# A change to a kernel

A Trainium2 kernel in raw Bass. Each change is traced through the code before it is run; then its result is given, and at the end why.

## The inputs

From the reference program:

~~~python
kernel_name = 'mk_gnn_preln_d1_gnn_r32_a49891'
_drawn_inputs = setup_inputs
def setup_inputs(seed: int=0):
    np.random.seed(seed)
    _w = jnp.asarray
    def _rec_inputs():
        import jax
        import jax.numpy as jnp
        _gk = jax.random.key(seed)
        x = -0.0006008 + 1.001 * jax.random.normal(jax.random.fold_in(_gk, 1), (3125, 256), jnp.float32)
        src = jax.random.randint(jax.random.fold_in(_gk, 2), (50000,), 0, 3125, jnp.int32)
        dst = jnp.minimum((3125 * jax.random.uniform(jax.random.fold_in(_gk, 3), (50000,)) ** 2.0).astype(jnp.int32), 99999)
        _o = jnp.argsort(dst, stable=True)
        src = src[_o]
        dst = dst[_o]
        return (x, src, dst)
    x, src, dst = _rec_inputs()
    def _L0_gnn_setup():
        import jax, jax.numpy as jnp
        import numpy as np
        N_NODES = 10000
        N_EDGES = 10000
        IN_CH = 256
        LATENT = 128
        OUT_CH = 256
        def _glorot(key, fan_in, fan_out):
            s = jnp.sqrt(2.0 / (fan_in + fan_out)).astype(jnp.float32)
            return jax.random.normal(key, (fan_in, fan_out), dtype=jnp.float32) * s
        def _sage_conv(x, src, dst, Wl, Wr, b):
            n = x.shape[0]
            agg = jax.ops.segment_sum(x[src], dst, num_segments=n)
            deg = jax.ops.segment_sum(jnp.ones_like(dst, dtype=x.dtype), dst, num_segments=n)
            mean = agg / jnp.maximum(deg, 1.0)[:, None]
            return mean @ Wl + x @ Wr + b
        key = jax.random.key(seed)
        ks = jax.random.split(key, 16)
        x = jax.random.normal(ks[0], (N_NODES, IN_CH), dtype=jnp.float32)
        edge_index = jax.random.randint(ks[1], (2, N_EDGES), 0, N_NODES, dtype=jnp.int64)
        dims = [(IN_CH, 2 * LATENT), (2 * LATENT, LATENT), (LATENT, 2 * LATENT), (2 * LATENT, OUT_CH)]
        params = {}
        for i, (fi, fo) in enumerate(dims, start=1):
            params[f'Wl{i}'] = _glorot(ks[2 + 3 * (i - 1)], fi, fo)
            params[f'Wr{i}'] = _glorot(ks[3 + 3 * (i - 1)], fi, fo)
            params[f'b{i}'] = jnp.zeros((fo,), dtype=jnp.float32)
        return {'x': x, 'edge_index': edge_index, **params}
    _L0_gnn_all = _L0_gnn_setup()
    _L0_gnn_in = {k: v for k, v in _L0_gnn_all.items() if k in ('Wl1', 'Wr1', 'b1', 'Wl2', 'Wr2', 'b2', 'Wl3', 'Wr3', 'b3', 'Wl4', 'Wr4', 'b4')}
    del _L0_gnn_all
    return {'x': x, 'src': src, 'dst': dst, 'L0_gnn_Wl1': _L0_gnn_in['Wl1'], 'L0_gnn_Wr1': _L0_gnn_in['Wr1'], 'L0_gnn_b1': _L0_gnn_in['b1'], 'L0_gnn_Wl2': _L0_gnn_in['Wl2'], 'L0_gnn_Wr2': _L0_gnn_in['Wr2'], 'L0_gnn_b2': _L0_gnn_in['b2'], 'L0_gnn_Wl3': _L0_gnn_in['Wl3'], 'L0_gnn_Wr3': _L0_gnn_in['Wr3'], 'L0_gnn_b3': _L0_gnn_in['b3'], 'L0_gnn_Wl4': _L0_gnn_in['Wl4'], 'L0_gnn_Wr4': _L0_gnn_in['Wr4'], 'L0_gnn_b4': _L0_gnn_in['b4']}
def setup_inputs(seed=0):
    import zlib
    import numpy as np
    out = dict(_drawn_inputs(seed))
    spreads = {'L0_gnn_b1': (0.0, 0.1),
     'L0_gnn_b2': (0.0, 0.1),
     'L0_gnn_b3': (0.0, 0.1),
     'L0_gnn_b4': (0.0, 0.1)}
    factors = {}
    for name, (base, spread) in spreads.items():
        noise = np.random.default_rng([zlib.crc32(name.encode()), seed]).standard_normal(out[name].shape)
        drawn = base * np.exp(spread * noise) if base else spread * noise
        out[name] = jnp.asarray(drawn.astype(out[name].dtype))
    for name, factor in factors.items():
        out[name] = (out[name] * factor).astype(out[name].dtype)
    return out
~~~

## The kernel

This version passes the check below. Parts that the changes do not touch are left out, as marked.

~~~python
import concourse.bass as bass
from concourse import mybir
from contextlib import ExitStack, contextmanager
class Order:
    def __init__(self, engine, semaphore):
        self.engine, self.semaphore, self.count, self.before = engine, semaphore, 0, 0
    def after(self, instruction):
        instruction.then_inc(self.semaphore, 1)
        self.count += 1
        self.engine.wait_ge(self.semaphore, self.before + self.count)
    @contextmanager
    def rounds(self, done_rounds, per_round, n_rounds):
        start = self.count
        self.before, self.count = done_rounds * per_round + start, 0
        yield
# ... lines 16 to 22 stand in the diff
    E = src.shape[0]
    F2 = Wl2.shape[1]
    NT = -(-N // P)
    TAIL = N - (NT - 1) * P
    TPC = 4
    CH = TPC * P
    NFULL = (NT - 1) // TPC
    NCH = NFULL + 1
    assert NFULL * TPC == NT - 1 and 0 < TAIL <= P
    ET = -(-E // P)
    EG = -(-ET // P)
    WIN = 8
    PAIRS = -(-N // (2 * WIN))
    NWIN = 2 * PAIRS
    WPC = CH // WIN
    WTAIL = NWIN - NFULL * WPC
    KEYS = WIN * NT
    NPAD = NWIN * WIN
    PAD_DST = NPAD - 1
    assert PAD_DST >= N
    WCOLS = 4
    WP = NWIN // WCOLS
    assert WP * WCOLS == NWIN and WP <= P
    RING = 6
    BATCH = 4
    STEPS = ([21, 11, 9, 8, 7, 6, 6, 6] + [5] * 8 + [4] * 8 + [3] * 104 + [2] * NWIN)[:NWIN]
    def pairs_of(c):
        return list(range(c * WPC // 2, min((c + 1) * WPC // 2, PAIRS)))
    def steps_of(pairs):
        return sum(STEPS[2 * w] + STEPS[2 * w + 1] for w in pairs)
    ORDER = [NFULL - 1, NFULL] + list(range(NFULL - 2, -1, -1))
    assert NCH % 2 == 1 and NCH >= 5
    DUE = {-1: ORDER[0:1], 0: ORDER[1:3], **{q: [ORDER[q + 1]] for q in range(2, NCH - 2)}}
    FILLS = {q: [w for c in DUE.get(q, []) for w in pairs_of(c)] for q in range(-1, NCH)}
    spread = pairs_of(ORDER[-1])
    even = sum(steps_of(FILLS[q] + spread * (q == 0)) for q in range(0, NCH)) / (NCH - 2)
    for q in [0] + list(range(2, NCH - 2)):
        more = []
        while steps_of(FILLS[q] + more + spread[-1:]) <= even:
            more.insert(0, spread.pop())
        FILLS[q] += more
    FILLS[NCH - 2] = spread
    DUE[NCH - 2] = [ORDER[-1]]
    FILL = [w for q in range(-1, NCH) for w in FILLS[q]]
# ... lines 67 to 72 stand in the diff
        at = HOT_AT[w // 2] + STEPS[w - 1] * (w % 2)
        if not RUNS or RUNS[-1][2] != STEPS[w] or RUNS[-1][0] + RUNS[-1][1] != w:
            RUNS.append([w, 0, STEPS[w], at])
        RUNS[-1][1] += 1
    TRAILING = 0.1
    def script(q):
        events, left, total = [], list(FILLS[q]), steps_of(FILLS[q])
        for k in range(NT):
            if q >= 0:
                events.append(("sum", k))
            while left and total - steps_of(left) < total * (1 - TRAILING) * (k + 1) / NT:
                events.append(("window", left.pop(0)))
            if k == NT - 1:
                events.append(("summed", k))
# ... lines 87 to 91 left out
    TCOLS = (ET + max(STEPS) + BATCH + 1) // 2 * 2
    H0_SCALE = 2048.0
    FP16_ROOM = 32768.0
    EPS = 1e-5
    FAR = 1024.0
    ctx = ExitStack()
    with ctx:
        def sb(name, shape, dt):
            return ctx.enter_context(nc.sbuf_tensor(name, shape, dt))
        def pb(name, shape, dt):
            return ctx.enter_context(nc.psum_tensor(name, shape, dt))
        def sem(name):
            return ctx.enter_context(nc.semaphore(name))
        counts = sb("counts", [P, NT, NPAD], f16)
# ... lines 106 to 120 stand in the diff
        b4rows = late[:, 2 * D + 2 * F2:2 * D + 2 * F2 + D]
        plan = sb("plan", [1, NWIN, 2], i32)
        heavy = sb("heavy", [1, NCH], i32)
        W14 = sb("W14", [P, 2, 2, D], f32)
        Wl2_sb = sb("Wl2_sb", [P, 2, F2], f32)
        aggT = sb("aggT", [P, 2, CH], f32)
        selfT = sb("selfT", [P, 2, CH], f32)
        newT = sb("newT", [P, 2, CH], f32)
        partsT = sb("partsT", [P, 2, CH], f16)
# ... lines 130 to 137 stand in the diff
        stats = sb("stats", [P, TPC, 6], f32)
        moments = sb("moments", [P, TPC, 2], f32)
        rstd = sb("rstd", [P, NCH, TPC], f32)
# ... lines 141 to 148 stand in the diff
            def take(*shape):
                size = 1
                for n in shape:
                    size *= n
                r = next(r for r in room if r[1] + size <= r[2])
                at = counts[:, r[0], :].bitcast(f32)[:, r[1]:r[1] + size]
                r[1] += size
                if len(shape) == 2:
                    at = at.rearrange("p (a b) -> p a b", a=shape[0])
                if len(shape) == 3:
                    at = at.rearrange("p (a b c) -> p a b c", a=shape[0], b=shape[1])
                return at
            return take
        XROWS = NCH
        x_in = [region(0, ORDER[2] * CH, [c])(TPC, D) for c in range(NCH)]
        lasting = region(CH, ORDER[2] * CH, range(XROWS, XROWS + 8))
        scratch = taker([[k, (ORDER[2] * CH if k < XROWS + 8 else 0) // 2, NPAD // 2] for k in range(NT)])
        meets = scratch(WCOLS * EG * P // 2).bitcast(f16).rearrange("p (h t) -> p h t", h=WCOLS)
        meets_b = scratch(WCOLS * EG * P // 2).bitcast(f16).rearrange("p (h t) -> p h t", h=WCOLS)
        picked = scratch(WCOLS * EG * P // 2).bitcast(f16).rearrange("p (h t) -> p h t", h=WCOLS)
        step_number = scratch(NSTEPS)
        step_win_key = scratch(NSTEPS)
        step_tile = scratch(NSTEPS)
        chosen = [scratch(NSTEPS) for _ in range(EG)]
        src_rows = scratch(EG, P).bitcast(i32)
        dst_rows = scratch(EG, P).bitcast(i32)
        tile_rows = scratch(EG, P).bitcast(i32)
        within_rows = scratch(EG, P).bitcast(i32)
        dst_f = scratch(EG, P)
        tile_f = scratch(EG, P)
        within_f = scratch(EG, P)
        key_f = scratch(EG, P)
        tile_up = scratch(EG * P // 2).bitcast(f16)
        tile_down = scratch(EG * P // 2).bitcast(f16)
        span = scratch(2, EG)
        win_first = scratch(WCOLS)
        win_last = scratch(WCOLS)
        lo_far = scratch(WCOLS)
        lo = scratch(WCOLS)
        hi = scratch(WCOLS)
        tile_number = scratch(EG)
# ... lines 190 to 195 stand in the diff
        more_tiles = planning(NWIN)
        rounds_i = more_tiles.bitcast(i32)
        rounds_f = planning(NWIN)
        heavy_up = planning(NWIN)
        steps_row = planning(NWIN)
        place_up = planning(NWIN)
        heavy_f = planning(NCH)
        wsq1 = [lasting(2, D) for _ in range(2)]
        wsq2 = [lasting(2, F2) for _ in range(2)]
        wsq3 = [lasting(D) for _ in range(2)]
        norm1 = [lasting(D) for _ in range(2)]
        norm2 = [lasting(F2) for _ in range(2)]
        norm3 = [lasting(D) for _ in range(2)]
        bound = lasting(D)
        bound_b = lasting(D)
        sq_row = lasting(D)
        rownorm = lasting(4)
        tops = lasting(3)
        window_ps = pb("window_ps", [P, 2, 512], f32)
        degree_ps = pb("degree_ps", [P, 512], f32)
        agg_ps = pb("agg_ps", [P, 2, 512], f32)
        lin_ps = pb("lin_ps", [P, 2, 512], f32)
        turn_ps = pb("turn_ps", [P, 2 * TPC, P], f16)
        rdeg_d = nc.dram_tensor("rdeg_d", [1, NCH * CH], f32, kind="Internal").ap()
        hT_d = [nc.dram_tensor(f"hT{i}_d", [P, 2, NCH * CH], f32, kind="Internal").ap() for i in range(4)]
        H_d = [None] + [nc.dram_tensor(f"H{i}_d", [P, NT, 2 * w], f16, kind="Internal").ap()
# ... lines 222 to 254 left out
        hot_made = sem("hot_made")
        hot_used = sem("hot_used")
# ... lines 257 to 279 left out
        turned = [sem(f"turned_{i}") for i in L]
        turn_copied = [sem(f"turn_copied_{i}") for i in L]
        H_stored = [sem(f"H_stored_{i}") for i in L]
        narrow_done = sem("narrow_done")
        summed = sem("summed")
        H_loaded = [sem(f"H_loaded_{i}") for i in range(NCH)]
        x4_loaded = sem("x4_loaded")
        x4_biased = sem("x4_biased")
        out_made = sem("out_made")
        out_stored = sem("out_stored")
        AGG = [0, 2, 1, 1, 2]
        SELF = [0, 2, 2, 1, 2]
        NEW = [0, 2, 1, 2, 2]
        TURNS = [0, 1, 1, 2, 0]
# ... lines 294 to 300 stand in the diff
        LAST = (TAIL, 1)
        def newH_flat(width):
            return newH[:, :, :, :].rearrange("p t h f -> p (t h f)")[:, 0:TPC * width].rearrange(
                "p (t w) -> p t w", t=TPC)
        def chunk_at(q):
            return ORDER[q] if isinstance(q, int) else q * -1 + NFULL
        def size_of(c):
            return LAST if isinstance(c, int) and c == NFULL else FULL
        def both(q, full, last):
            return full * q - (full - last if not isinstance(q, int) or q > 1 else 0)
        def over_places(eng, do):
            do(1, 1)
            do(2, 0)
            with eng.Fori(1, NCH // 2) as i:
                do(2 * i + 1, 1)
                do(2 * i + 2, 0)
        def chunk_cols(c, n):
            return bass.ds(c * CH, n)
# ... lines 319 to 323 left out
        def _(sp):
# ... lines 325 to 362 left out
            small(bT[:, 0:2], b1.rearrange("(k p) -> p k", p=P), True)
            small(bT[:, 2:3], b2.rearrange("(k p) -> p k", p=P), True)
            small(bT[:, 3:5], b3.rearrange("(k p) -> p k", p=P), True)
            for i, b in enumerate((b1, b2, b3)):
                small(bias_rows[i][:, 0:b.shape[0]],
                      b.rearrange("(o n) -> o n", o=1).broadcast_to([P, b.shape[0]]))
            assert nw == NW
            for c in range(NCH):
                store_h0T(c)
            for l in (1, 2, 3, 4):
# ... lines 373 to 378 left out
                def load_rdeg(q):
                    c = chunk_at(q)
                    n, t = size_of(c)
                    sp.dma_start(rdeg[:, 0:n], rdeg_d[0:1, chunk_cols(c, n)].broadcast_to([P, n])
# ... lines 383 to 394 left out
                def store_H(q):
# ... lines 396 to 398 left out
                    sp.dma_start(H_d[l][:, bass.ds(c * TPC, t), :], newH_flat(2 * F2 * TURNS[l])[:, 0:t, :]
                                 ).then_inc(H_stored[l], 16)
                def store_out(q):
# ... lines 402 to 404 left out
                    o = newT[:, :, :].rearrange("p a b -> p (a b)").rearrange("p (t f) -> p t f", t=TPC)
# ... lines 406 to 417 left out
                def after(q, last=False):
                    sp.wait_ge(lin_done[l], both(q + 1, LIN[l], 1 if l == 4 else LIN[l]))
                    if not last:
# ... lines 421 to 424 left out
                    if l < 4:
                        store_new(q)
                        if l == 1 and not last:
                            store_rdeg(q + 1)
                        store_H(q)
                    else:
                        store_out(q)
                        if not last:
# ... lines 433 to 440 left out
                if l == 2:
# ... lines 442 to 444 left out
                    sp.dma_start(b4rows, b4.rearrange("(o n) -> o n", o=1).broadcast_to([P, D])
# ... lines 446 to 456 left out
                if l < 4:
# ... lines 458 to 460 left out
                    for c in ORDER[:-1]:
                        a, b = c * TPC, c * TPC + size_of(c)[1]
                        sp.dma_start(H_to[:, a:b, :], H_d[l][:, a:b, :]).then_inc(H_loaded[c], 16)
                after(NCH - 1, last=True)
                if l < 4:
                    sp.wait_ge(H_stored[l], 16 * NCH)
                    a = ORDER[-1] * TPC
                    sp.dma_start(H_to[:, a:a + TPC, :], H_d[l][:, a:a + TPC, :]).then_inc(H_loaded[ORDER[-1]], 16)
            sp.wait_ge(out_stored, 16 * NCH)
        @block.gpsimd
        def _(pool):
            order = Order(pool, pool_order)
            nc.gpsimd.memset(src_rows[:, EG - 1, :], 0).then_inc(pads_set, 1)
            nc.gpsimd.memset(dst_rows[:, EG - 1, :], PAD_DST).then_inc(pads_set, 1)
            order.after(nc.gpsimd.memset(ident32[:, :], 0.0))
            nc.gpsimd.affine_select(out=ident32[:, :], in_=ident32[:, :], compare_op=ALU.not_equal,
                                    fill=1.0, base=0, pattern=[[-1, P]], channel_multiplier=1
                                    ).then_inc(consts_made, 1)
            made = 1
            assert made == CONSTS_TURN
            def numbers(ap, pattern, base=0, rows=0):
                nonlocal made
                made += 1
                nc.gpsimd.iota(ap, pattern=pattern, base=base, channel_multiplier=rows,
                               allow_small_or_imprecise_dtypes=True).then_inc(consts_made, 1)
            def fill(ap, value):
                nonlocal made
                made += 1
                nc.gpsimd.memset(ap, value).then_inc(consts_made, 1)
            fill(eps[:, :], EPS)
            numbers(win_first, [[WIN * WP, WCOLS]], rows=WIN)
            numbers(win_last, [[WIN * WP, WCOLS]], base=WIN - 1, rows=WIN)
            numbers(tile_up, [[1, EG * P]], base=1)
            numbers(tile_down, [[-1, EG * P]], base=int(FAR))
            numbers(tile_number, [[P, EG]], rows=1)
            assert made == CONSTS_RANGE
            for w, n, k, at in RUNS:
                cols = slice(at, at + n * k)
                numbers(step_number[:, cols], [[0, n], [1, k]])
                numbers(step_win_key[:, cols], [[-KEYS, n], [0, k]], base=-KEYS * w)
                numbers(steps_row[:, w:w + n], [[0, n]], base=k)
# ... lines 502 to 509 stand in the diff
            fill(ones16[:, :], 1.0)
            fill(ones32, 1.0)
            fill(unscale[:, 0:1], 1.0 / H0_SCALE)
            pool.wait_ge(consts_made, made)
            made += 1
            nc.gpsimd.tensor_copy(ident16[:, :], ident32[:, :]).then_inc(consts_made, 1)
            assert made == CONSTS, (made, CONSTS)
            pool.wait_ge(late_loaded, LATE)
            def bias_x(q):
                n, t = size_of(chunk_at(q))
                pool.wait_ge(x4_loaded, 16 * (q + 1))
                for i in range(t):
                    q = P if n == CH else n
                    nc.gpsimd.tensor_tensor(x4[0:q, i, :], x4[0:q, i, :], b4rows[0:q, :], ALU.add
# ... lines 524 to 528 left out
        def heavy_group(q):
            return (hots_after(q) // RING + 1) % 2
        def heavy_windows(eng, c, regs, do):
# ... lines 532 to 534 left out
            with eng.If(n_heavy > 0):
                with eng.Fori(0, n_heavy) as i:
                    w = (c * WPC + i).with_bounds(min_val=0, max_val=NWIN - 1)
                    eng.load(regs[1:3], plan[0:1, bass.ds(w, 1), :])
                    do(w, eng.snap(regs[1], min_val=0, max_val=ET + max(STEPS)),
                       eng.snap(regs[2], min_val=1, max_val=ET))
        @block.vector
        def _(dve):
# ... lines 543 to 553 left out
            v.scalar_tensor_tensor(out=key_f, in0=dst_f, scalar=float(NT), in1=tile_f, op0=ALU.mult,
                                   op1=ALU.add).then_inc(edge_rows_ready, 1)
            def h0_moments(c):
                n, t = size_of(c)
                dve.wait_ge(x_loaded[c], 16)
                for i in range(t):
                    order.after(v.bn_stats(stats[:, i, :], x_in[c][:, i, :])) if i == t - 1 else v.bn_stats(
                        stats[:, i, :], x_in[c][:, i, :])
                if c > 0:
                    dve.wait_ge(root_made, c)
                for i in range(t):
                    v.bn_aggr(moments[:, i, :], stats[:, i, :]).then_inc(moments_made, 1)
            def h0_shift(c):
                n, t = size_of(c)
                dve.wait_ge(root_made, c + 1)
                order.after(v.reciprocal(rstd[:, c, 0:t], rstd[:, c, 0:t]))
                v.scalar_tensor_tensor(out=shift[:, c, 0:t], in0=moments[:, 0:t, 0], scalar=-1.0,
                                       in1=rstd[:, c, 0:t], op0=ALU.mult, op1=ALU.mult).then_inc(shift_made, 1)
            def h0_rest(c):
                n, t = size_of(c)
                dve.wait_ge(h0_high, c + 1)
                tiles = slice(c * TPC, c * TPC + t)
# ... lines 576 to 584 left out
            v.tensor_copy(edge_key, window_ps[:, 0, 0:TCOLS]).then_inc(edge_tables, 1)
            v.tensor_copy(edge_src, window_ps[:, 1, 0:TCOLS]).then_inc(edge_tables, 1)
            dve.wait_ge(spans_turned, 1)
            dve.wait_ge(consts_made, CONSTS_RANGE)
# ... lines 589 to 598 left out
            order.after(v.tensor_tensor(meets[tiles], meets_b[tiles], tile_down[0:WP, 0:ET].unsqueeze(1).broadcast_to(
# ... lines 600 to 606 left out
            v.tensor_copy(lo_row, degree_ps[:, 0:NWIN]).then_inc(lo_copied, 1)
            dve.wait_ge(lo_copied, 1)
            dve.wait_ge(consts_made, CONSTS)
            for w, n, k, at in RUNS:
                cols = slice(at, at + n * k)
                ins = v.tensor_tensor(step_tile[:, cols].rearrange("p (n k) -> p n k", k=k),
                                      lo_row[:, w:w + n].unsqueeze(2).broadcast_to([P, n, k]),
                                      step_number[:, cols].rearrange("p (n k) -> p n k", k=k), ALU.add)
            order.after(ins)
            for g in range(EG):
                ins = v.tensor_scalar(chosen[g], step_tile, tile_number[:, g:g + 1], None, ALU.is_equal)
            ins.then_inc(steps_chosen, 1)
            order.after(v.tensor_tensor(picked[tiles], meets_b[tiles], tile_up[0:WP, 0:ET].unsqueeze(1).broadcast_to(
                [WP, WCOLS, ET]), ALU.mult))
            v.tensor_reduce(out=hi[0:WP, :], in_=picked[tiles], axis=AX.X, op=ALU.max).then_inc(ranges_found, 1)
            def plan_heavy():
                dve.wait_ge(ranges_turned, 2)
                order.after(v.tensor_tensor(more_tiles, degree_ps[:, 0:NWIN], lo_row, ALU.subtract))
                order.after(v.tensor_tensor(more_tiles, more_tiles, steps_row, ALU.subtract))
                v.tensor_tensor(plan[0:1, :, 0], lo_row[0:1, :], steps_row[0:1, :], ALU.add).then_inc(plan_made, 1)
                order.after(v.tensor_scalar(rounds_f, more_tiles, float(BATCH - 1), float(BATCH), ALU.add, ALU.max))
# ... lines 628 to 635 left out
                order.after(v.tensor_single_scalar(rounds_i[0:1, :], rounds_i[0:1, :], BATCH.bit_length() - 1,
# ... lines 637 to 641 left out
            for a in range(2):
                dve.wait_ge(steps_turned, a + 1)
                for at in range(0, NSTEPS, 512):
                    n = min(512, NSTEPS - at)
                    ps = (agg_ps, window_ps)[a][:, at // 512, 0:n]
                    if a == 0:
                        ins = v.tensor_copy(step_src[:, at:at + n], ps)
                    else:
                        ins = v.tensor_tensor(step_key[:, at:at + n], ps, step_win_key[:, at:at + n], ALU.add)
# ... lines 651 to 683 left out
            def bound_h3():
# ... lines 685 to 687 left out
                order.after(v.tensor_scalar(bound, bound, rownorm[:, 3:4], None, ALU.mult))
                with_bias(D, 2)
                order.after(v.tensor_reduce(out=tops[:, 2:3], in_=bound, axis=AX.X, op=ALU.max))
                order.after(v.tensor_scalar(tops, tops, 1e-30, 1.0 / FP16_ROOM, ALU.max, ALU.mult))
                order.after(v.reciprocal(tops, tops))
                order.after(v.tensor_single_scalar(scale[:, :].bitcast(i32), tops.bitcast(i32), 0x7F800000,
                                                   ALU.bitwise_and))
                v.reciprocal(unscale[:, 1:4], scale[:, :]).then_inc(scales_made, 1)
            regs = [dve.alloc_register(f"dve_plan{i}") for i in range(3)]
            batches = dve.alloc_register("dve_batches")
            dve.reg_mov(batches, 0)
            def window(w):
                for at in range(HOT_AT[w], HOT_AT[w] + steps_of([w])):
                    group = at // RING
# ... lines 702 to 714 stand in the diff
                done = hots_after(q)
                dve.wait_ge(hot_used, done)
                def rounds(w, first, n):
                    with dve.Fori(0, n) as r:
# ... lines 719 to 729 stand in the diff
                for c in DUE[q]:
                    heavy_windows(dve, c, regs, rounds)
                dve.wait_ge(batch_used, dve.snap(batches, min_val=0, max_val=NWIN * ET) + 1)
            def scale_agg(l, q, bank):
                n, t = size_of(chunk_at(q))
                if l > 1:
                    dve.wait_ge(rdeg_loaded[l], 16 * (q + 1))
                if not isinstance(q, int) or q > 0:
                    dve.wait_ge(lin_done[l], both(q, LIN[l], 1 if l == 4 else LIN[l]))
                for h in range(AGG[l]):
                    dve.wait_ge(agg_done[l], AGG[l] * q + h + 1)
                    v.scalar_tensor_tensor(out=aggT[:, h, 0:n], in0=(agg_ps, window_ps)[bank][:, h, 0:n],
                                           scalar=unscale[:, l - 1:l], in1=rdeg[:, 0:n], op0=ALU.mult,
                                           op1=ALU.mult).then_inc(agg_scaled[l], 1)
            def low_part(l, q, h):
                n, t = size_of(chunk_at(q))
                dve.wait_ge(high_done[l], TURNS[l] * q + h + 1)
                v.scalar_tensor_tensor(out=partsT[:, 1, 0:n], in0=(lin_ps if l == 1 else newT)[:, h, 0:n],
                                       scalar=scale[:, l - 1:l], in1=partsT[:, 0, 0:n], op0=ALU.mult,
# ... lines 749 to 800 left out
            def add_out(q):
                n, t = size_of(chunk_at(q))
                dve.wait_ge(x4_biased, both(q + 1, TPC, 1))
# ... lines 804 to 806 left out
                o = newT[:, :, :].rearrange("p a b -> p (a b)").rearrange("p (t f) -> p t f", t=TPC)
                for g, (at, k) in enumerate(((0, 2), (2, 2)) if n == CH else ((0, 1),)):
                    dve.wait_ge(lin_done[4], both(q, 2, 1) + g + 1)
                    v.tensor_tensor(o[0:rows_, at:at + k, :],
                                    lin_ps[0:rows_, g, 0:k * D].rearrange("p (t f) -> p t f", t=k),
                                    x4[0:rows_, at:at + k, :], ALU.add).then_inc(out_made, 1)
# ... lines 813 to 830 left out
        def _(act):
# ... lines 832 to 834 left out
            def h0_root(c):
                n, t = size_of(c)
                act.wait_ge(moments_made, TPC * c + t)
                a.activation(rstd[:, c, 0:t], moments[:, 0:t, 1], ACT.Sqrt, bias=eps[:, 0:1]).then_inc(root_made, 1)
            def h0_relu(c):
                n, t = size_of(c)
                act.wait_ge(shift_made, c + 1)
                for i in range(t):
                    a.activation(x_in[c][:, i, :], x_in[c][:, i, :], ACT.Relu, bias=shift[:, c, i:i + 1],
                                 scale=rstd[:, c, i:i + 1]).then_inc(h0_made, 1)
                act.wait_ge(h0_made, TPC * c + t)
                a.activation(H[:, c * TPC:c * TPC + t, 0, :], x_in[c][:, 0:t, :], ACT.Copy, scale=H0_SCALE
# ... lines 847 to 849 left out
                act.wait_ge(h0_turned, 2 * c + 2)
                if c > 0:
                    act.wait_ge(hT_stored[0], 16 * c)
                a.activation(newT[:, 1, 0:t * P], lin_ps[:, 1, 0:t * P], ACT.Copy).then_inc(h0T_copied, 1)
            def norms(i):
                into, width = ((norm1, D), (norm2, F2), (norm3, D))[i]
                act.wait_ge(squares_summed, i + 1)
                for j in range(2):
                    ins = a.activation(into[j], lin_ps[:, i % 2, j * width:(j + 1) * width], ACT.Sqrt)
                ins.then_inc(norms_made, 1)
            def root_row(i):
                act.wait_ge(rows_summed, i + 1)
                a.activation(rownorm[:, 2 * i + 1:2 * i + 2], rownorm[:, 2 * i:2 * i + 1], ACT.Sqrt
                             ).then_inc(rows_rooted, 1)
# ... lines 864 to 870 stand in the diff
            act.reg_mov(done_heavy, 0)
            def heavy_of(q):
# ... lines 873 to 879 stand in the diff
                    heavy_windows(act, c, regs, store)
            def relu(l, q):
                n, t = size_of(chunk_at(q))
                bias = {1: 0, 2: 2, 3: 3}[l]
                if not isinstance(q, int) or q > 0:
                    act.wait_ge(hT_stored[l], 16 * q)
                    act.wait_ge(low_done[l], TURNS[l] * q)
                for h in range(NEW[l]):
                    if l == 2:
                        act.wait_ge(summed, q + 1)
                        source = newT[:, 1, 0:n]
                    else:
                        act.wait_ge(lin_done[l], NEW[l] * q + h + 1)
                        source = lin_ps[:, h, 0:n]
                    a.activation(newT[:, h, 0:n], source, ACT.Relu, bias=bT[:, bias + h:bias + h + 1]
                                 ).then_inc(relu_done[l], 1)
            def high_part(l, q, h):
# ... lines 897 to 903 left out
                a.activation(partsT[:, 0, 0:n], (lin_ps if l == 1 else newT)[:, h, 0:n], ACT.Copy,
                             scale=scale[:, l - 1:l]).then_inc(high_done[l], 1)
# ... lines 906 to 911 left out
            act.wait_ge(step_tables, 2 * -(-NSTEPS // 512))
# ... lines 913 to 951 left out
        def _(pe):
# ... lines 953 to 955 left out
            for a in range(2):
                for g in range(EG):
                    last = m(lin_ps[:, a, g * P:(g + 1) * P], span[:, a, g:g + 1].broadcast_to([P, P]), ident32[:, :],
                             start=True, stop=True)
            last.then_inc(spans_turned, 1)
            for a, rows_ in enumerate((within_f, key_f)):
                pe.wait_ge(edge_rows_ready, a + 1)
                for g in range(EG):
                    last = nc.tensor.transpose(window_ps[:, 1 - a, g * P:(g + 1) * P], rows_[:, g, :], ident32[:, :])
                last.then_inc(edges_turned, 1)
            def turn_range(column):
                for h in range(WCOLS):
                    last = m(degree_ps[:, h * WP:(h + 1) * WP], column[0:WP, h:h + 1].broadcast_to([WP, P]),
                             ident32[0:WP, 0:WP], start=True, stop=True)
                last.then_inc(ranges_turned, 1)
            pe.wait_ge(ranges_found, 1)
            turn_range(lo)
            def h0_turn(c):
                n, t = size_of(c)
                pe.wait_ge(h0_made, TPC * c + t)
                if c > 0:
                    pe.wait_ge(h0T_copied, 2 * c)
                for f in range(2):
                    for i in range(t):
                        last = nc.tensor.transpose(lin_ps[:, f, i * P:(i + 1) * P],
                                                   x_in[c][:, i, f * P:(f + 1) * P], ident32[:, :])
                    last.then_inc(h0_turned, 1)
            pe.wait_ge(steps_chosen, 1)
            pe.wait_ge(edge_tables, 2)
            for a, rows_ in enumerate((within_f, key_f)):
                for at in range(0, NSTEPS, 512):
                    n = min(512, NSTEPS - at)
                    for g in range(EG):
                        last = m((agg_ps, window_ps)[a][:, at // 512, 0:n], rows_[:, g, :], chosen[g][:, at:at + n],
                                 start=(g == 0), stop=(g == EG - 1))
                last.then_inc(steps_turned, 1)
# ... lines 992 to 995 left out
            pe.wait_ge(consts_made, CONSTS)
            def squares(i):
# ... lines 998 to 1003 left out
                for j in range(2):
                    for k in range(halves):
                        last = m(lin_ps[:, i % 2, j * width:(j + 1) * width], ones32,
                                 sq[j][:, k, :] if halves == 2 else sq[j], start=(k == 0), stop=(k == halves - 1))
                last.then_inc(squares_summed, 1)
            def open_window(bank):
                m(window_ps[:, bank, 2 * KEYS:2 * KEYS + 2], ones16[:, :], ones16[:, 0:2], start=True, stop=False)
            def close_window(bank, done):
                m(window_ps[:, bank, 2 * KEYS:2 * KEYS + 2], ones16[:, :], ones16[:, 0:2], start=False,
                  stop=True).then_inc(done, 1)
            def window(w):
                at = FILL_AT[w]
                if at >= 2:
                    pe.wait_ge(window_stored, at - 1)
                open_window(at % 2)
# ... lines 1019 to 1026 stand in the diff
            batches = pe.alloc_register("pe_batches")
            done_heavy = pe.alloc_register("pe_heavy")
            pe.reg_mov(batches, 0)
            pe.reg_mov(done_heavy, 0)
            pe.sem_inc(batch_used, 1)
            pe.sem_inc(heavy_stored, 1)
            def heavy_of(q):
                if not DUE.get(q):
                    return
                pe.wait_ge(window_stored, filled_after(q))
# ... lines 1037 to 1048 stand in the diff
                    close_window(0, heavy_counted)
                    pe.reg_add(done_heavy, done_heavy, 1)
                for c in DUE[q]:
                    heavy_windows(pe, c, regs, add)
                pe.wait_ge(heavy_stored, pe.snap(done_heavy, min_val=0, max_val=NWIN) + 1)
            def lin(l, q):
                n, t = size_of(chunk_at(q))
                pe.wait_ge(agg_scaled[l], AGG[l] * (q + 1))
                pe.wait_ge(self_loaded[l], 16 * (q + 1))
                if l == 4:
                    if not isinstance(q, int) or q > 0:
                        pe.wait_ge(out_made, both(q, 2, 1))
                    for g in range(2 if n == CH else 1):
                        for i in range(2 if n == CH else 1):
                            rows_ = P if n == CH else n
# ... lines 1064 to 1066 left out
                            for j, (h, w) in enumerate(ops):
                                last = m(lin_ps[0:rows_, g, i * D:(i + 1) * D], h, w, start=(j == 0),
                                         stop=(j == len(ops) - 1))
                        last.then_inc(lin_done[4], 1)
# ... lines 1071 to 1073 left out
                for h in range(1 if l == 2 else 2):
                    cols = slice(h * P, (h + 1) * P)
                    if l == 1:
                        ops = [(W14[:, 0, k, cols], aggT[:, k, 0:n]) for k in range(2)]
                        ops += [(W14[:, 1, k, cols], selfT[:, k, 0:n]) for k in range(2)]
                    elif l == 2:
                        ops = [(Wr2_sb[:, k, :], selfT[:, k, 0:n]) for k in range(2)]
                    else:
                        ops = [(W3[:, 0, cols], aggT[:, 0, 0:n]), (W3[:, 1, cols], selfT[:, 0, 0:n])]
                    for i, (w, r) in enumerate(ops):
                        last = m(lin_ps[:, h, 0:n], w, r, start=(i == 0), stop=(i == len(ops) - 1))
                    last.then_inc(lin_done[l], 1)
            def narrow(q):
                n, t = size_of(chunk_at(q))
                pe.wait_ge(relu_done[1], 2 * (q + 1))
                for k in range(2):
                    last = m(lin_ps[:, 0, 0:n], Wl2_sb[:, k, :], newT[:, k, 0:n], start=(k == 0), stop=(k == 1))
                last.then_inc(narrow_done, 1)
            def turn(l, q, h):
# ... lines 1093 to 1097 left out
                for i in range(t):
                    for part in range(2):
                        last = nc.tensor.transpose(turn_ps[0:rows_, 2 * i + part, :],
                                                   partsT[:, part, i * P:i * P + rows_], ident16[:, :])
                last.then_inc(turned[l], 1)
            def add_sources(l, q, bank, k, first, final):
# ... lines 1104 to 1106 left out
                for h in range(AGG[l]):
                    for part in range(2):
                        last = m((agg_ps, window_ps)[bank][:, h, 0:n], H_of[:, k, part, h * P:(h + 1) * P],
                                 counts[:, k, chunk_cols(c, n)], start=first and part == 0,
                                 stop=final and part == 1)
                    if final:
                        last.then_inc(agg_done[l], 1)
            def add_degrees(q, k):
                c = chunk_at(q)
                n, t = size_of(c)
                last = m(degree_ps[:, 0:n], ones16[:, :], counts[:, k, chunk_cols(c, n)], start=(k == 0),
                         stop=(k == NT - 1))
                if k == NT - 1:
                    last.then_inc(degree_done, 1)
            pe.wait_ge(step_tables, 2 * -(-NSTEPS // 512))
# ... lines 1122 to 1128 left out
            for q in range(NCH):
# ... lines 1130 to 1133 left out
                for kind, k in script(q):
# ... lines 1135 to 1138 left out
                    for d in range(2 * k, min(2 * k + 2, NT)):
                        add_degrees(q, d)
                    add_sources(1, q, 0, k, k == 0, k == NT - 1)
# ... lines 1142 to 1153 left out
            for l in (2, 3, 4):
# ... lines 1155 to 1160 left out
                def place(q, bank):
# ... lines 1162 to 1164 left out
                    for k in range(NT):
                        add_sources(l, q, bank, k, k == 0, k == NT - 1)
# ... lines 1167 to 1169 left out
                tiles = [(c, k) for c in ORDER for k in range(c * TPC, min((c + 1) * TPC, NT))]
                for i, (c, k) in enumerate(tiles):
                    pe.wait_ge(H_loaded[c], 16 * (l - 1))
                    add_sources(l, 0, 0, k, i == 0, i == NT - 1)
# ... lines 1174 to 1180 left out
def kernel(**inputs):
# ... lines 1182 to 1191 left out
    args.append(nc.dram_tensor("out_0_dram", inputs['x'].shape, _mybir.dt.float32, kind="ExternalOutput").ap())
# ... lines 1193 to 1195 left out
~~~

## The check

Each version is built for the chip and then run in the instruction-level simulator with its race detector on. The run must end, and the outputs must be finite and agree with the reference within bounds. A version can fail by a data race, a semaphore race, a deadlock, NaN or inf, wrong values, a read of memory that it has not written, or a refusal by the build. The simulator fills memory that was never written with NaN and refuses most reads of bytes that still belong to an earlier tile.

## Change 1, to the kernel above

~~~diff
--- before.py
+++ after.py
@@ -16,7 +16,7 @@
         assert self.count == per_round, (self.count, per_round)
         self.before, self.count = 0, start + per_round * n_rounds
 def sage_stack_kernel(nc, x, src, dst, Wl1, Wr1, b1, Wl2, Wr2, b2, Wl3, Wr3, b3, Wl4, Wr4, b4, out):
-    f32, f16, i32 = mybir.dt.float32, mybir.dt.float16, mybir.dt.int32
+    f32, f16, bf16, i32 = mybir.dt.float32, mybir.dt.float16, mybir.dt.bfloat16, mybir.dt.int32
     ALU, ACT, AX = mybir.AluOpType, mybir.ActivationFunctionType, mybir.AxisListType
     P = 128
     N, D = x.shape
@@ -67,6 +67,7 @@
     FILL_AT = {w: i for i, w in enumerate(FILL)}
     HOT_AT = {w: steps_of(FILL[:FILL_AT[w]]) for w in FILL}
     NSTEPS = -(-sum(STEPS) // RING) * RING
+    assert KEYS <= 256 and P <= KEYS
     assert NSTEPS <= 1024
     RUNS = []
     for w in (2 * pair + half for pair in FILL for half in range(2)):
@@ -106,15 +107,15 @@
         H = sb("H", [P, NT, 2, D], f16)
         Hn = H[:, :, :, :].rearrange("p t h f -> p (t h f)")[:, 0:NT * 2 * F2].rearrange(
             "p (t h f) -> p t h f", t=NT, h=2)
-        sizes = [2 * P * RING, RING * KEYS, P * RING, TCOLS, NSTEPS, 2 * TCOLS, 2 * NSTEPS]
+        sizes = [2 * P * RING, 2 * KEYS * RING, KEYS * RING, TCOLS, NSTEPS, 2 * TCOLS, NSTEPS]
         early = sb("early", [P, sum(sizes)], f16)
         place = [sum(sizes[:i]) for i in range(len(sizes) + 1)]
         part = [early[:, place[i]:place[i + 1]] for i in range(len(sizes))]
         hot_src = part[0].rearrange("p (g n r) -> p g n r", g=2, r=RING)
-        hot_key = part[1].rearrange("p (r n) -> p r n", r=RING)
-        src_numbers = part[2].rearrange("p (n r) -> p n r", r=RING)
-        edge_src, step_src = part[3], part[4]
-        edge_key, step_key = part[5].bitcast(f32), part[6].bitcast(f32)
+        hot_key = part[1].rearrange("p (g n r) -> p g n r", g=2, r=RING)
+        numbers_to = part[2].bitcast(bf16).rearrange("p (n r) -> p n r", r=RING)
+        edge_src, step_src, step_key = (part[i].bitcast(bf16) for i in (3, 4, 6))
+        edge_key = part[5].bitcast(f32)
         late = early[:, 0:2 * (2 * D + 2 * F2 + D)].bitcast(f32)
         W3 = late[:, 0:2 * D].rearrange("p (a n) -> p a n", a=2)
         Wr2_sb = late[:, 2 * D:2 * D + 2 * F2].rearrange("p (k n) -> p k n", k=2)
@@ -130,8 +131,6 @@
         newH = sb("newH", [P, TPC, 2, D], f16)
         rdeg = sb("rdeg", [P, CH], f32)
         ident16 = sb("ident16", [P, P], f16)
-        ident32 = sb("ident32", [P, P], f32)
-        ones16 = sb("ones16", [P, P], f16)
         bT = sb("bT", [P, 5], f32)
         scale = sb("scale", [P, 3], f32)
         unscale = sb("unscale", [P, 4], f32)
@@ -141,8 +140,8 @@
         shift = sb("shift", [P, NCH, TPC], f32)
         eps = sb("eps", [P, 1], f32)
         upper = newH[:, TPC // 2:TPC, :, :].rearrange("p t h f -> p (t h f)")
-        key_numbers = upper[:, 0:KEYS]
-        win_key = upper[:, KEYS:KEYS + 2 * NWIN].bitcast(f32)
+        win_key = upper[:, 0:2 * NWIN].bitcast(f32)
+        ones16 = upper[:, 2 * NWIN:2 * NWIN + P]
         def region(first, last, rows_):
             return taker([[k, first // 2, last // 2] for k in rows_])
         def taker(room):
@@ -190,6 +189,7 @@
         W3s = [lasting(D) for _ in range(2)]
         Wr2s = lasting(2, F2)
         ones32 = lasting(P)
+        ident32 = lasting(P)
         bias_rows = [lasting(D) for _ in range(3)]
         planning = region(CH + 2 * D, ORDER[2] * CH, range(XROWS + 2, XROWS + 8))
         lo_row = planning(NWIN)
@@ -294,7 +294,7 @@
         LIN = [0, 2, 1, 2, 2]
         NW = 12
         CONSTS_TURN, CONSTS_RANGE = 1, 7
-        CONSTS = CONSTS_RANGE + 9 + 3 * len(RUNS) + 2
+        CONSTS = CONSTS_RANGE + 8 + 3 * len(RUNS) + 2
         LATE = 16 * 6
         x4 = newH[:, :, :, :].rearrange("p t h f -> p (t h f)").bitcast(f32).rearrange("p (t f) -> p t f", t=TPC)
         FULL = (CH, TPC)
@@ -502,8 +502,7 @@
             idle = slice(sum(STEPS), NSTEPS)
             fill(step_tile[:, idle], 0.0)
             fill(step_win_key[:, idle], -float(KEYS * NWIN))
-            numbers(src_numbers, [[1, P], [0, RING]])
-            numbers(key_numbers, [[1, NT], [NT, WIN]])
+            numbers(numbers_to, [[1, KEYS], [0, RING]])
             numbers(win_key, [[-KEYS, NWIN]])
             numbers(place_up[:, 0:NFULL * WPC], [[0, NFULL], [1, WPC]], base=1)
             numbers(place_up[:, NFULL * WPC:], [[1, WTAIL]], base=1)
@@ -702,13 +701,12 @@
                     if at % RING == 0:
                         if group >= 2:
                             dve.wait_ge(hot_used, (group - 1) * RING)
-                        v.tensor_tensor(hot_src[:, group % 2, :, :], src_numbers,
+                        v.tensor_tensor(hot_src[:, group % 2, :, :], numbers_to[:, 0:P, :],
                                         step_src[:, at:at + RING].unsqueeze(1).broadcast_to([P, P, RING]),
                                         ALU.is_equal)
-                    if at >= RING:
-                        dve.wait_ge(hot_used, at - RING + 1)
-                    v.tensor_scalar(hot_key[:, at % RING, :], key_numbers, step_key[:, at:at + 1], None,
-                                    ALU.is_equal).then_inc(hot_made, 1)
+                        v.tensor_tensor(hot_key[:, group % 2, :, :], numbers_to,
+                                        step_key[:, at:at + RING].unsqueeze(1).broadcast_to([P, KEYS, RING]),
+                                        ALU.is_equal).then_inc(hot_made, 1)
             def heavy_of(q):
                 if not DUE.get(q):
                     return
@@ -719,11 +717,11 @@
                         made = dve.snap(batches, min_val=0, max_val=NWIN * ET)
                         dve.wait_ge(batch_used, made + 1)
                         tile = (first + BATCH * r).with_bounds(min_val=0, max_val=TCOLS - BATCH)
-                        v.tensor_tensor(hot_src[:, heavy_group(q), :, 0:BATCH], src_numbers[:, :, 0:BATCH],
+                        v.tensor_tensor(hot_src[:, heavy_group(q), :, 0:BATCH], numbers_to[:, 0:P, 0:BATCH],
                                         edge_src[:, bass.ds(tile, BATCH)].unsqueeze(1).broadcast_to(
                                             [P, P, BATCH]), ALU.is_equal)
                         for j in range(BATCH):
-                            last = v.tensor_scalar(hot_key[:, j, :], key_numbers, edge_key[:, bass.ds(tile + j, 1)],
+                            last = v.tensor_scalar(hot_key[:, heavy_group(q), :, j], numbers_to[:, :, 0], edge_key[:, bass.ds(tile + j, 1)],
                                                    win_key[:, bass.ds(w, 1)], ALU.subtract, ALU.is_equal)
                         last.then_inc(batch_made, 1)
                         dve.reg_add(batches, batches, 1)
@@ -864,7 +862,7 @@
             def store_window(w):
                 act.wait_ge(window_counted, FILL_AT[w] + 1)
                 a.activation(counts[:, :, 2 * w * WIN:2 * (w + 1) * WIN].rearrange("p t (a w) -> p a t w", a=2),
-                             window_ps[:, FILL_AT[w] % 2, 0:2 * KEYS].rearrange("p (a t w) -> p a t w", a=2, w=WIN),
+                             window_ps[:, FILL_AT[w] % 2, 0:2 * KEYS].rearrange("p (a w t) -> p a t w", a=2, w=WIN),
                              ACT.Copy).then_inc(window_stored, 1)
             regs = [act.alloc_register(f"act_plan{i}") for i in range(3)]
             done_heavy = act.alloc_register("act_heavy")
@@ -873,7 +871,7 @@
                 def store(w, first, n):
                     act.wait_ge(heavy_counted, act.snap(done_heavy, min_val=0, max_val=NWIN) + 1)
                     a.activation(counts[:, :, bass.ds(w * WIN, WIN)],
-                                 window_ps[:, 0, 0:KEYS].rearrange("p (t w) -> p t w", w=WIN),
+                                 window_ps[:, 0, 0:KEYS].rearrange("p (w t) -> p t w", w=WIN),
                                  ACT.Copy).then_inc(heavy_stored, 1)
                     act.reg_add(done_heavy, done_heavy, 1)
                 for c in DUE.get(q, []):
@@ -1019,8 +1017,9 @@
                 for i in range(steps_of([w])):
                     k = HOT_AT[w] + i
                     cols = slice(0, KEYS) if i < STEPS[2 * w] else slice(KEYS, 2 * KEYS)
-                    pe.wait_ge(hot_made, k + 1)
-                    m(window_ps[:, at % 2, cols], hot_src[:, k // RING % 2, :, k % RING], hot_key[:, k % RING, :],
+                    if k % RING == 0:
+                        pe.wait_ge(hot_made, k // RING + 1)
+                    m(window_ps[:, at % 2, cols], hot_src[:, k // RING % 2, :, k % RING], hot_key[:, k // RING % 2, :, k % RING],
                       start=False, stop=False).then_inc(hot_used, 1)
                 close_window(at % 2, window_counted)
             regs = [pe.alloc_register(f"pe_plan{i}") for i in range(3)]
@@ -1037,12 +1036,12 @@
                 def add(w, first, n):
                     pe.wait_ge(heavy_stored, pe.snap(done_heavy, min_val=0, max_val=NWIN) + 1)
                     open_window(0)
-                    m(window_ps[:, 0, 0:KEYS].rearrange("p (t w) -> p t w", w=WIN), ident16[:, :],
+                    m(window_ps[:, 0, 0:KEYS].rearrange("p (w t) -> p t w", w=WIN), ident16[:, :],
                       counts[:, :, bass.ds(w * WIN, WIN)], start=False, stop=False)
                     with pe.Fori(0, n):
                         pe.wait_ge(batch_made, pe.snap(batches, min_val=0, max_val=NWIN * ET) + 1)
                         for j in range(BATCH):
-                            last = m(window_ps[:, 0, 0:KEYS], hot_src[:, heavy_group(q), :, j], hot_key[:, j, :], start=False,
+                            last = m(window_ps[:, 0, 0:KEYS], hot_src[:, heavy_group(q), :, j], hot_key[:, heavy_group(q), :, j], start=False,
                                      stop=False)
                         last.then_inc(batch_used, 1)
                         pe.reg_add(batches, batches, 1)
~~~

### Trace

1. Hunks in order.
 - `bf16` is named.
 - `assert KEYS <= 256 and P <= KEYS` is added.
 - `early` is re-cut: `hot_key` gets two groups `(g n r)`, `numbers_to` is one bf16 table, `edge_src`, `step_src` and `step_key` become bf16 views.
 - The tensors `ident32` and `ones16` go. `ones16` becomes a slice of `upper` (in `newH`), replacing `key_numbers`; `ident32` becomes `lasting(P)` inside `counts`.
 - `CONSTS` drops by one; two iotas become one.
 - DVE builds a key group of RING steps in one `tensor_tensor`; `hot_made` counts groups.
 - Heavy batches use `hot_key[:, heavy_group(q), :, j]`.
 - The ACT stores and the PE identity matmul read `(w t)`; PE waits on `hot_made` once a group.

2. Numbers. N=3125, NT=25, NFULL=6, NCH=7, KEYS=200, PAIRS=196, NWIN=392, NPAD=3136. ORDER=[5,6,4,3,2,1,0]. STEPS sums to 74+40+32+312+528=986, so NSTEPS=990. ET=391, EG=4, TCOLS=416. The asserts hold: 200<=256, 128<=200, 990<=1024.

3. Does SBUF still fit? `early` was 1536+1200+768+416+990+832+1980=7722 elements and is 1536+2400+1200+416+990+832+990=8364, or 16728 bytes. Padded to 32: counts 156800, H 25600, early 16736, plan 3136, heavy 32, W14 4096, Wl2_sb 1024, aggT, selfT and newT 12288, partsT 2048, newH 4096, rdeg 2048, ident16 256, bT, scale and unscale 96, stats 96, moments 32, rstd and shift 256, eps 32. The sum is 228672. The active 224 KiB are 229376, which leaves 704. The earlier total was 228160, which already exceeds 208 KiB, so this build evidently does not hold back the 16 KiB descriptor scratch. The growth is 512 bytes; a small further reservation by the builder is not visible.

4. Alignment of the cut: part[5] starts at 1536+2400+1200+416+990=6542, an even f16 index, so its f32 view is on 4 bytes. `late` covers 0 to 2048: `hot_src` and the first 512 elements of `hot_key`. It covered `hot_src` and 512 elements of `hot_key` before too. Its load at line 442 and the waits ahead of it are left out; the readers underneath are still the same PE window matmuls.

5. Does `lasting(P)` push a neighbour into live bytes? Rows 7 to 14 of `counts` offer f32 columns 256 to 1024; `planning` takes columns from 512 in rows 9 to 14, so the early-loaded tables must avoid it.
 - W3s and Wr2s fill row 7. ones32 takes row 8 256-384, ident32 384-512, two bias rows 512-1024, the third bias row 9 256-512.
 - The third bias row stood at the same place before, since 128 left in row 8 could not hold 256. It stops where `lo_row` starts.
 - Then wsq1[0] is at row 9 512-1024, as before. The old 128-wide gap in row 8 took norm2[0]; now norm2 takes row 12 768-1024, and rownorm and tops move from row 12 896 to row 14 768-775.

6. Do those moved pieces meet `planning`? heavy_up is row 12 512-904, place_up row 14 512-904. ACT's `norms(0)` writes norm1 at row 12 256-768 before and after the change, over heavy_up, and `norms(1)` comes later behind `squares_summed` 2; the old norm2[1] was also on heavy_up. sq_row at row 14 512-768 already lay over place_up and rownorm is its row sum. The exact waits are left out, but the moved writes come after writes onto the same planning rows. Capacity ends at row 14 775, inside 1024.

7. Is `ident32` overwritten while in use? Its f16 columns are 768 to 1024, chunk 1, due at q=4. The shown readers are the turns of spans, edges, ranges and `h0_turn`, plus Pool's copy to `ident16`. The overwriting `store_window` waits `window_counted`, incremented by PE after those turns; PE waited `consts_made` CONSTS, which covers Pool's read. x_in occupies rows 0 to 6 and scratch starts at column 2048 in rows below 15, so row 8 is free of them. The writer is Pool's memset and affine_select, with `CONSTS_TURN` behind it.

8. `ones16` in `upper`: `upper` has 1024 elements; win_key takes 784, ones16 784-912. Layers 1 and 2 use `newH_flat(2 * F2 * TURNS[l])`, 4*256=1024 elements, the lower half. Layer 3 uses all 2048, but its writer follows PE's `turned[3]`, which PE issues after its last `add_degrees`. Pool fills it within CONSTS, and PE has `pe.wait_ge(consts_made, CONSTS)` before windows. The bytes are written and stay whole.

9. `CONSTS`: after 7 come 3 per run, then two idle fills, numbers_to, win_key, two place_up, ones16, ones32, unscale: 9, and ident16: 10 = 8+2. The `assert made == CONSTS` agrees.

10. Is bf16 exact enough? Table values 0 to 199 are exact. step_src and edge_src are places inside a tile, under 128. step_key is an f32 difference rounded on output; rounding is monotone and 0, -1 and 200 are representable, so a key outside the window cannot round into 0 to 199. The idle value -78400 stays negative. Heavy keys stay f32: `edge_key` and `win_key` are both fp32 pointer scalars, the same dtype as the Trainium skill's Vector engine page demands, and 78400 is below 2^24.

11. Key order. key_f = dst*NT + tile, so key minus window base is w*25+t. Column n of `numbers_to` is n, hence layout `(w t)`. The store `(a w t) -> p a t w`, the heavy store and the identity matmul's output all use it. Columns used are 0-399 plus 400-401 of 512, one bank. `open_window` clears the bank's bits; the strided identity write sets the 200 addressed columns, then the batches add. The PSUM page says a strided output sets only addressed columns, and here together they are all 200.

12. Operands: in0 `numbers_to` [P,200,6], in1 [P,6] broadcast to [P,KEYS,RING], output f16 [P,200,6]. The PE moving operand is [P,200] at step 6, f16 against f16. All start at partition 0.

13. The ring by hand.
 - k=0: DVE writes group 0 into slot 0, hot_made=1; PE waits 1.
 - k=6: slot 1, PE waits 2.
 - k=12: group 2 waits hot_used 6, so all slot-0 reads are complete before overwriting.
 - Middle, k=498: group 83, slot 1, wait 492.
 - Last group 164 begins at 984, wait 978; it slices 984:990, within NSTEPS. PE uses 984 and 985.
 - A window starting mid-group, for example k=32 in group 5, needs no new wait: PE passed k=30 in FILL order. The `hot_src` write precedes the incrementing `hot_key` write on the strict FIFO DVE.
 Deadlock? A group needs only steps below its own start; each was made earlier.

14. Heavy and ring: with done=100, group 16 (slot 0) is half used; `heavy_group` gives (16+1)%2=1. `dve.wait_ge(hot_used, done)` covers group 15's readers of slot 1. Group 17 then rewrites slot 1 after the closing `batch_used` wait. With done=96, group 16 is unwritten, slot 1 held group 15, fully used. BATCH=4 fits RING=6. The old per-step `hot_key` wait is covered by the group wait.

15. Weighing. No fault follows from the printed lines. The riskiest accesses are `ident32` among `counts` rows, closed by the chunk-1 due place q=4 behind `window_counted`, and the heavy use of the two-group `hot_key`, closed by `heavy_group(q)` and the `batch_used` wait. The residue is 704 bytes of space and unseen waits. The forecast is a pass.

Verdict before the run: it passes the check (chance of passing: 86 in 100).

### Result

The version was refused by the build.

~~~text
AssertionError: ran out of SBUF while allocating tensor scale (dt.float32[128, 3]); need 12B, have 12B (base=229332, top=229344)
  line 1192, in kernel: sage_stack_kernel(nc, *args)
  line 135, in sage_stack_kernel: scale = sb("scale", [P, 3], f32)
  line 101, in sb: return ctx.enter_context(nc.sbuf_tensor(name, shape, dt))
~~~

## Trying a fix

The message puts `scale` at base 229332 under top 229344. The 12 bytes fit only unpadded; on a 32-byte boundary they would start at 229344. `bT` holds 20 bytes, so it began at 229312. The tensors before it sum to 228160 in the trace's list, so likely 1152 bytes more are reserved, plus 32 above the top. Change 1 grows `early` by 1280 and drops 768 for `ident32` and `ones16`: 512 net. The line that sets it off is `sizes`, with two key groups and a 1200-element table. Tensors through `eps` would end at 229796, 452 bytes over. A repair must free those bytes and leave room for the later tensors too. `RING` scales all three grown parts; 5 keeps both groups and `BATCH` of 4.

~~~diff
--- before.py
+++ after.py
@@ -44,5 +44,5 @@
     WP = NWIN // WCOLS
     assert WP * WCOLS == NWIN and WP <= P
-    RING = 6
+    RING = 5
     BATCH = 4
     STEPS = ([21, 11, 9, 8, 7, 6, 6, 6] + [5] * 8 + [4] * 8 + [3] * 104 + [2] * NWIN)[:NWIN]
~~~

`early` falls from 8364 to 7508 elements, 16736 to 15040 padded bytes, so `eps` ends at 228100, 1244 below the top. `NSTEPS` stays 990, `part[5]` starts at the even index 5686, and `late` still lies inside `hot_src` and `hot_key`. The group wait at step 5g asks for 5g-5 uses, no more than the old per-step wait. New risks are runs of odd length and faults behind the build error; both look small. Chance of passing: 82 in 100.

The patched version passed the check.

The pass confirms that the build had run out of SBUF and that the smaller `early` frees enough; the patched version was not run on a chip. It cures the fault and keeps the grouped keys, but gives up a sixth step per group and some of the distance DVE may run ahead. "RING scales all three grown parts" is false: `2 * P * RING` did not grow; `2 * KEYS * RING` and `KEYS * RING` did. The 1152 bytes stay an inference.

## Why change 1 failed

The deciding rule is the allocator's: each tensor starts on a 32-byte boundary, inferred from the refusal, and must end at or below the `top` that the message prints. Counted that way, and with the inferred 1152 bytes, the kernel before the change ended at most 64 bytes below that `top`, so a net growth of 512 bytes could not fit. That limit comes from the message; the SBUF page's ≈208 KiB usable is lower, and even the passing kernel exceeds it.

On a chip. The build refuses this version, so no program exists and nothing reaches a chip.

The trace in hindsight. Step 3 reached the right place and closed it wrongly. Its sums are right: 228672 for the printed tensors, 228160 before the change. It set them against the bare 229376 and found "which leaves 704", which assumes that the allocator starts at zero and runs to the last byte of the active memory. The step itself wrote that "a small further reservation by the builder is not visible", and step 15 then listed the 704 bytes as mere residue beside a forecast of a pass.

The printed code shows a net growth of 512 bytes in a memory with at most 1244 bytes free beforehand, so any fixed overhead above 732 would refuse the build. The message implies 1184, which the printed code does not show. The tight margin called for a much lower chance of passing than 86.

The refusal came before the ring or the keys were exercised. The patched version keeps the key order of step 11 and the bf16 tables of step 10, and it passed; the ring counts of step 13 were run with groups of five, not six.

To carry over. When a change to a nearly full SBUF grows a tensor, compare the net growth with the old slack, and treat a margin of a few hundred bytes against the raw 224 KiB as a likely refusal, since the allocator's base and top may lie inside that range. Count each small tensor as a 32-byte start.
